# A change to a kernel

A Trainium2 kernel in raw Bass. Each change is traced through the code before it is run; then its result is given, and at the end why.

## The inputs

From the reference program:

~~~python
kernel_name = 'mk_prb_d2_jaxref_r8_d7b606'
~~~

The reference program's inputs, by name, type and shape:

~~~text
L0_attn_x: float32 [16, 512, 128]
L0_attn_wq: float32 [128, 128]
L0_attn_bq: float32 [128]
L0_attn_wk: float32 [32, 128]
L0_attn_bk: float32 [32]
L0_attn_wv: float32 [32, 128]
L0_attn_bv: float32 [32]
L0_attn_wo: float32 [128, 128]
L0_attn_bo: float32 [128]
L0_ffn_norm1_w: float32 [128]
L0_ffn_norm2_w: float32 [128]
L0_ffn_Wq: float32 [128, 128]
L0_ffn_Wdkv: float32 [64, 128]
L0_ffn_Wuk: float32 [128, 64]
L0_ffn_Wuv: float32 [128, 64]
L0_ffn_Wo: float32 [128, 128]
L0_ffn_ln_g: float32 [64]
L0_ffn_ln_b: float32 [64]
L0_ffn_gate_w: float32 [4, 128]
L0_ffn_gate_b: float32 [4]
L0_ffn_W1: float32 [4, 512, 128]
L0_ffn_b1: float32 [4, 512]
L0_ffn_W2: float32 [4, 128, 512]
L0_ffn_b2: float32 [4, 128]
L1_attn_Wq: float32 [128, 128]
L1_attn_bq: float32 [128]
L1_attn_Wk: float32 [128, 8]
L1_attn_bk: float32 [8]
L1_attn_Wv: float32 [128, 8]
L1_attn_bv: float32 [8]
L1_attn_Wo: float32 [128, 128]
L1_attn_bo: float32 [128]
L1_ffn_w_gate: int32 [384, 128]
L1_ffn_w_up: int32 [384, 128]
L1_ffn_w_down: int32 [128, 384]
~~~

## The kernel

This version passes the check below. Parts that the changes do not touch are left out, as marked.

~~~python
from contextlib import ExitStack
import numpy as np
import concourse.bass as bass
from concourse import mybir
# ... lines 5 to 10 stand in the diff
P = 128
BATCH, SEQ, D = 16, 512, 128
TILES = SEQ // P
HEADS, HD = 16, 8
GROUP = 4
# ... lines 16 to 19 left out
VHEADS = {"M": HEADS, "A": 4, "B": 2}
KV0 = 4
# ... lines 22 to 27 stand in the diff
PARTS = 3
PRODUCTS = PARTS * PARTS
# ... lines 30 to 33 left out
KCH = {"M": D, "A": KV0 * HD, "B": HD}
LOWEST = -3.0e38
MASKED = -1.0e30
WCOLS = {}
_at = 0
for _n, _w in (("a_wq", 128), ("a_wk", KCH["A"]), ("a_wv", 32), ("a_wo", 128),
               ("m_wq", 128), ("m_wqs", 128), ("m_wdkv", LATENT), ("m_wo", 128), ("gate", EXPERTS),
               ("b_wq", 128), ("b_wk", KCH["B"]), ("b_wv", HD), ("b_wo", 128)):
# ... lines 42 to 52 stand in the diff
PERIOD = 12
# ... lines 54 to 58 left out
CLUSTERS = {"M": ((0, 4), (4, 8), (8, 10)), "A": ((0, 4), (4, 8), (8, 12), (12, 16)),
            "B": ((0, 4), (4, 8), (8, 12), (12, 16))}
T = dict(x_load=-0.9, x_norm=-0.011, res0=1.0, x_scaled=0.46, turn_xr=0.9, m_q=1.107, split_mq=1.25, m_lat=0.98,
# ... lines 62 to 69 stand in the diff
    "PE": dict(),
# ... lines 71 to 77 stand in the diff
    out = []
    def put(t, name, *args):
        out.append((t + LEAD, len(out), name, args))
# ... lines 81 to 87 left out
    for what in ("xr", "xn"):
# ... lines 89 to 91 left out
    for a in "MAB":
# ... lines 93 to 111 left out
        if a == "M":
            put(e + T["o_proj"] + T["x2_norm"], "x2_norm")
    e0, step = T["e0"], T["step"]
# ... lines 115 to 131 stand in the diff
    put(b0 + T["res1"], "res1_start")
    put(b0 + T["turn_x1"], "turn", "x1")
# ... lines 134 to 141 left out
def ordered(late={}):
    rows = ((t + late.get(name, 0.0), order, name, args) for t, order, name, args in stages())
    return sorted((t % PERIOD, order, name, args, int(t // PERIOD)) for t, order, name, args in rows)
def spare_users(name, *args):
    a, g = (args + (None, None))[:2]
    return {
# ... lines 148 to 150 left out
        "b_q": [("bq_full", 1)], "b_k": [("bk_full", 1)], "b_v": [("bv_ready", 1)],
        "shift_turn": [(f"{a}_nmT", g + 1)] if name == "shift_turn" else [],
# ... lines 153 to 166 stand in the diff
    nc.disable_value_cache = True
    ctx = ExitStack()
    with ctx:
        def sb(name, shape, dt=F32):
            return ctx.enter_context(nc.sbuf_tensor(name, shape, dt))
        def pb(name):
            return ctx.enter_context(nc.psum_tensor(name, [P, 512], F32))
        def sem(name):
            return ctx.enter_context(nc.semaphore(name))
        w = sb("w", [P, WN])
# ... lines 177 to 184 stand in the diff
        ident = sb("ident", [P, P])
# ... lines 186 to 195 left out
        factored = sb("factored", [P, TILES, D])
# ... lines 197 to 200 left out
        r2T = sb("r2T", [P, SEQ])
        acc = sb("acc", [P, TILES, D])
        x1T = sb("x1T", [P, SEQ])
        res1 = sb("res1", [P, TILES, D])
        lat = sb("lat", [P, TILES, LATENT])
        latn = sb("latn", [P, TILES, LATENT])
        latT = sb("latT", [P, SEQ])
# ... lines 208 to 212 left out
        rest = sb("rest", [P, SEQ])
# ... lines 214 to 230 left out
        l1mv = sb("l1mv", [P, TILES, 2])
# ... lines 232 to 249 stand in the diff
                ("xr_T", 1), ("xn_T", 1), ("r2_T", 1), ("x1_T", 1),
                ("mq_ps", 2), ("mk_ps", 2), ("rope_dve", 4), ("mq_full", 1), ("mk_full", 1),
                ("lat_ps", 1), ("lat_copied", 1), ("lat_bn", 1), ("lat_stats", 1), ("lat_rstd", 2),
                ("latn_ready", 1), ("latT_ps", 1), ("latT_ready", 1), ("mv_ps", 1), ("mv_ready", 1),
# ... lines 254 to 267 stand in the diff
        for a in "MBA":
            declare(f"{a}_s1_ps", 64)
# ... lines 270 to 292 left out
        def total(b, name, k=None):
            per = PER[name]
            return (b.i - b.o) * per + (per if k is None else k)
        def last_user(b, turn, key, name, k):
            was = turn.get(key)
            turn[key] = (name, k, b.i - b.o)
            if was is None:
                return []
            n, kk, batch = was
            return [(sig[n], batch * PER[n] + kk)]
        def walk(steps, table=table):
            for i in range(BATCH + LAST):
                for _, _, name, args, o in table:
                    if name in steps and 0 <= i - o < BATCH:
                        steps[name](At(i, o), *args)
        SPARE, SLOT, BANK, BANK2 = {}, {}, {}, {}
        for _, _, name, args, _ in table:
# ... lines 310 to 319 left out
        def rowv(name):
# ... lines 321 to 326 stand in the diff
            return ap.rearrange("p (t d) -> p t d", t=TILES)
# ... lines 328 to 345 left out
        def _(sp):
            for dst, src in ((w, w_all), (wl, w_lat), (vec, v_all), (rot, rope)):
                sp.dma_start(dst[:], src).then_inc(ld_w, 16)
            sp.dma_start(row[:], r_all.partition_broadcast(P)).then_inc(ld_w, 16)
            def load_rest():
                sp.wait_ge(setup_pool, 1)
# ... lines 352 to 361 stand in the diff
                if not b.first:
                    sp.wait_ge(sig["xn_ready"], total(b.prev, "xn_ready"))
                if not b.first:
                    sp.wait_ge(sig["res0_ready"], total(b.prev, "res0_ready"))
                sp.dma_start(xs[:], batch(x, b)).then_inc(sig["x_loaded"], 16)
                if b.first:
                    load_rest()
            def shift_turn(b, a, g):
# ... lines 370 to 376 left out
            def pack(b, s, r):
# ... lines 378 to 386 left out
                if is_q:
                    dst, src = qp[a][r:ROWS1:PRODUCTS], parts["q"][:, r // PARTS, :]
                else:
                    dst, src = kp[a][r:ROWS1:PRODUCTS], parts["k"][0:KCH[a], r % PARTS, :]
                sp.dma_start(dst, src).then_inc(sig[f"{s}_packed"], 16)
            def o_proj(b, a):
# ... lines 393 to 399 stand in the diff
        def _(pe):
            banks = {}
            pe.wait_ge(ld_w, 16 * 5)
            pe.wait_ge(setup_pool, 1)
            turn_bank, turn_pv = {}, {}
            def misc_bank(b, name, k):
                m = SPARE[name, k]
                for s_last, value in last_user(b, turn_bank, m, name, k):
                    pe.wait_ge(s_last, value)
                return misc[m]
            def in_columns(dst, lhsT, rhs, start=True, stop=True):
                for at in range(0, lhsT.shape[1], TILE):
                    n = min(TILE, lhsT.shape[1] - at)
                    ins = pe.matmul(dst[at:at + n], lhsT[:, at:at + n], rhs, start=start, stop=stop,
                                    tile_position=(0, at))
                return ins
# ... lines 416 to 519 left out
            def o_turn(b, a):
# ... lines 521 to 523 left out
            def o_proj(b, a):
# ... lines 525 to 529 left out
            def gate(b):
                m = misc_bank(b, "logits", 1)
                pe.wait_ge(sig["r2_T"], total(b, "r2_T"))
# ... lines 533 to 553 stand in the diff
                    pe.wait_ge(setup_dve, 3)
# ... lines 555 to 557 left out
            def ff_down(b):
                m = misc_bank(b, "res_b", 1)
                pe.wait_ge(sig["ff_hid"], total(b, "ff_hid"))
                for t in range(TILES):
                    for c in range(FCH):
                        ins = in_columns(m[:, P * t:P * t + P], hf[:, c, P * t:P * t + P], wd[:, c, :],
                                         c == 0, c == FCH - 1)
                ins.then_inc(sig["ffd_ps"], 1)
# ... lines 566 to 576 stand in the diff
            def stats(b, src, bns, mvs, chain, done):
                for t in range(TILES):
                    ins = v.bn_stats(bns[:, t, :], src[:, t, :])
                ins.then_inc(sig[chain], 1)
                v.wait_ge(sig[chain], total(b, chain))
# ... lines 582 to 584 left out
            def x_norm(b):
# ... lines 586 to 594 left out
            def x_scaled(b):
                v.wait_ge(sig["x_rstd"], total(b, "x_rstd"))
                if not b.first:
                    v.wait_ge(sig["turned_xn"], total(b.prev, "turned_xn"))
                if not b.first:
                    v.wait_ge(sig["xr_ready"], total(b.prev, "xr_ready"))
                if not b.first:
                    v.wait_ge(sig["x2_ready"], total(b.prev, "x2_ready"))
# ... lines 603 to 609 stand in the diff
                    v.wait_ge(s_last, value)
                normed(factored, acc, l1mv, sq1[:, 1], "x1n_ready")
            def rope_mul(b, s, first, factor):
                for s_last, value in last_user(b, turn_full, s[1], f"{s}_split", 4):
                    v.wait_ge(s_last, value)
# ... lines 615 to 622 left out
            def m_q(b):
                rope_mul(b, "mq", 1, SCALE)
            def m_k(b):
                rope_mul(b, "mk", 3, 1.0)
            def m_lat(b):
# ... lines 628 to 636 left out
            def m_lat_turn(b):
                v.wait_ge(sig["lat_rstd"], total(b, "lat_rstd"))
                if not b.first:
                    v.wait_ge(sig["latT_ps"], total(b.prev, "latT_ps"))
                normed(latn, lat, lmv, lsq[:, 1], "latn_ready")
# ... lines 642 to 647 stand in the diff
            def query(b, s, ps, bias):
                v.wait_ge(sig[ps], total(b, ps, 1))
                for s_last, value in last_user(b, turn_full, s[1], f"{s}_split", 4):
                    v.wait_ge(s_last, value)
# ... lines 652 to 659 left out
            def value(b, a, ps, bias, done):
# ... lines 661 to 664 left out
                src = misc[SPARE[done, 1]][:, 0:TILES * n * HD].rearrange("p (t h d) -> p t h d", t=TILES, d=HD)
# ... lines 666 to 668 left out
                for dst, heads in halves:
                    ins = v.tensor_tensor(dst, src[:, :, heads], bv[:, :, heads], ALU.add)
# ... lines 671 to 713 left out
                    v.tensor_tensor(acc[:], four(m), acc[:], ALU.add).then_inc(sig["gqa_added"], 1)
# ... lines 715 to 718 left out
            def x2_norm(b):
# ... lines 720 to 723 left out
            def gate(b):
# ... lines 725 to 730 left out
                if not b.first:
                    v.wait_ge(sig["one_hot"], total(b.prev, "one_hot"))
                m = misc[SPARE["logits", 1]][:, 0:TILES * EXPERTS].rearrange("p (t e) -> p t e", t=TILES)
                v.tensor_tensor(lg[:], m, rowv("gate_b").unsqueeze(1).broadcast_to([P, TILES, EXPERTS]),
                                       ALU.add).then_inc(sig["logits"], 1)
                v.wait_ge(sig["logits"], total(b, "logits"))
# ... lines 737 to 768 stand in the diff
                    v.wait_ge(sig["x1_rstd"], total(b.prev, "x1_rstd"))
                stats(b, acc, l1bn, l1mv, "x1_bn", "x1_stats")
            def ff_up(b, c):
# ... lines 772 to 780 left out
            def ff_down(b):
# ... lines 782 to 784 left out
            steps = dict(x_norm=x_norm, x_scaled=x_scaled, x1_scaled=x1_scaled, x2_scaled=x2_scaled,
                         m_q=m_q, m_k=m_k, m_lat=m_lat,
# ... lines 787 to 790 left out
                         b_q=lambda b: query(b, "bq", "b_ps", "b_bq"),
# ... lines 792 to 810 stand in the diff
                if what in ("xr", "r2"):
# ... lines 812 to 819 left out
            def x_scaled(b):
                act.wait_ge(sig["xn_ready"], total(b, "xn_ready"))
                for s_last, value in last_user(b, turn_factored, 0, "turned_xr", 1):
                    act.wait_ge(s_last, value)
# ... lines 824 to 830 stand in the diff
                last_user(b, turn_factored, 0, "turned_x1", 1)
            def m_v(b):
# ... lines 833 to 836 left out
                src = misc[SPARE["mv_ready", 1]][:].rearrange("p (n j d) -> p n j d", j=two, d=HD)
                dst = vv["M"][:].rearrange("p t h c -> p (t h) c").rearrange("p (n j) c -> p n j c", j=two)
# ... lines 839 to 842 left out
            def shift_turn(b, a, g):
# ... lines 844 to 848 left out
            def score_exp(b, a, g, u):
                n = UNITS2[a] * g + u
                act.wait_ge(sig[f"{a}_s2_ps"], total(b, f"{a}_s2_ps", n + 1))
                slot = SLOT[a, g, u]
# ... lines 853 to 856 left out
            def out_copy(b, a, g):
                act.wait_ge(sig[f"{a}_pv"], total(b, f"{a}_pv", len(CLUSTERS[a]) * (2 * g + 2)))
                for s_last, value in last_user(b, turn_osb, g % 2, f"{a}_ot_ps", g + 1):
                    act.wait_ge(s_last, value)
                act.activation(osb[:, g % 2, :], pv[0][:], ACT.Copy).then_inc(sig[f"{a}_osb"], 1)
            def o_turn(b, a):
                act.wait_ge(sig[f"{a}_oT_ps"], total(b, f"{a}_oT_ps"))
# ... lines 864 to 882 stand in the diff
                    act.wait_ge(sig["ff_hid"], total(b, "ff_hid", c))
                act.activation(th, misc[SPARE["ff_gate", c + 1]][:], ACT.Tanh, scale=0.5) \
# ... lines 885 to 891 stand in the diff
            turn_nms, turn_parts = {}, {}
# ... lines 893 to 914 left out
            def chain(b, name, k, ins):
                ins.then_inc(sig[name], 1)
                pool.wait_ge(sig[name], total(b, name, k))
# ... lines 918 to 934 left out
                pool.tensor_tensor(res0[:], xs[:], rowv("a_bo").unsqueeze(1).broadcast_to([P, TILES, D]),
                                          ALU.add).then_inc(sig["res0_ready"], 1)
# ... lines 937 to 979 left out
            def x2_norm(b):
# ... lines 981 to 984 left out
                pool.tensor_tensor(acc[:], x2[:], res0[:], ALU.add).then_inc(sig["acc_base"], 1)
# ... lines 986 to 992 left out
                power(sq2[:, 3, :], sq2[:, 2, :]).then_inc(sig["x2_rstd"], 1)
# ... lines 994 to 1000 stand in the diff
                chain(b, "one_hot", 2, pool.tensor_scalar(seen[:, 0, :], e[0], -1.0, 1.0, ALU.mult, ALU.add))
                chain(b, "one_hot", 3, pool.tensor_tensor(o[1], e[1], seen[:, 0, :], ALU.mult))
                chain(b, "one_hot", 4, pool.tensor_tensor(seen[:, 1, :], seen[:, 0, :], o[1], ALU.subtract))
# ... lines 1004 to 1016 stand in the diff
                    pool.wait_ge(sig["x1n_ready"], total(b.prev, "x1n_ready"))
                chain(b, "x1_rstd", 1, pool.tensor_scalar(sq1[:, 0, :], l1mv[:, :, 1], 1.0, 1e-5, ALU.mult, ALU.add))
                power(sq1[:, 1, :], sq1[:, 0, :]).then_inc(sig["x1_rstd"], 1)
            def res1_start(b):
                if not b.first:
                    pool.wait_ge(sig["y_stored"], total(b.prev, "y_stored"))
                pool.tensor_tensor(res1[:], acc[:], rowv("b_bo").unsqueeze(1).broadcast_to([P, TILES, D]),
# ... lines 1024 to 1030 stand in the diff
    import concourse.bacc as bacc
    from concourse.bass_utils import run_bass_kernel_spmd
# ... lines 1033 to 1038 left out
    def attn(n):
        return a["L0_attn_" + n]
    def ffn(n):
        return a["L0_ffn_" + n]
# ... lines 1043 to 1048 left out
    w_all = np.concatenate([cols[n] for n in WCOLS], axis=1)
    w_lat = np.zeros((P, 384), np.float32)
    w_lat[:LATENT] = np.concatenate([ffn("Wuk").T[:, q_at], ffn("Wuk").T[:, swap[q_at]], ffn("Wuv").T], axis=1)
    v_all = np.zeros((P, VN), np.float32)
# ... lines 1053 to 1064 stand in the diff
    inv_freq = (1.0 / 10000.0 ** (np.arange(half, dtype=np.float32) / half)).astype(np.float32)
    angle = np.arange(SEQ, dtype=np.float32)[:, None] * inv_freq[None, :]
    ch = np.arange(D) % HD
# ... lines 1068 to 1081 stand in the diff
~~~

## The check

Each version is built for the chip and then run in the instruction-level simulator with its race detector on. The run must end, and the outputs must be finite and agree with the reference within bounds. A version can fail by a data race, a semaphore race, a deadlock, NaN or inf, wrong values, a read of memory that it has not written, or a refusal by the build. The simulator fills memory that was never written with NaN and refuses most reads of bytes that still belong to an earlier tile.

## Change 1, to the kernel above

~~~diff
--- before.py
+++ after.py
@@ -5,6 +5,7 @@
 F32 = mybir.dt.float32
 BF16 = mybir.dt.bfloat16
 I32 = mybir.dt.int32
+U32 = mybir.dt.uint32
 ALU = mybir.AluOpType
 ACT = mybir.ActivationFunctionType
 AX = mybir.AxisListType
@@ -22,6 +23,24 @@
 LATENT = 64
 EXPERTS, HIDDEN = 4, 512
 HCH = HIDDEN // P
+MOE_TILES = TILES + EXPERTS - 1
+MOE_ROWS = MOE_TILES * P
+WSLOTS, HSLOTS = 3, 3
+XCOLS = {}
+_at = 0
+for _n, _w in (("w1", HIDDEN), ("b1", HCH), ("w2", HCH * D), ("b2", D)):
+    XCOLS[_n] = (_at, _at + _w)
+    _at += _w
+XN = _at
+CCOLS = {}
+_at = 0
+for _n, _w in (("before", P), ("ones", P), ("counts", EXPERTS * TILES), ("below", EXPERTS * EXPERTS),
+               ("places", MOE_TILES * (EXPERTS - 1))):
+    CCOLS[_n] = (_at, _at + _w)
+    _at += _w
+CN = _at
+ROUTE = 12
+TILE_EXPERTS, ROWS_OF = 8, 12
 FF1 = 384
 FCH = FF1 // P
 SCALE = float(HD) ** -0.5
@@ -42,11 +61,11 @@
     WCOLS[_n] = (_at, _at + _w)
     _at += _w
 WN = _at
-VCOLS = {n: i for i, n in enumerate(("a_bq", "a_bk", "norm1", "norm2", "ln_g", "ln_b", "b_bq", "b_bk", "b1"))}
-VN = len(VCOLS) - 1 + EXPERTS * HCH
+VCOLS = {n: i for i, n in enumerate(("a_bq", "a_bk", "norm1", "norm2", "ln_g", "ln_b", "b_bq", "b_bk"))}
+VN = len(VCOLS)
 RCOLS = {}
 _at = 0
-for _n, _w in (("a_bv", 32), ("a_bo", 128), ("gate_b", EXPERTS), ("b2", EXPERTS * D), ("b_bv", HD), ("b_bo", 128)):
+for _n, _w in (("a_bv", 32), ("a_bo", 128), ("gate_b", EXPERTS), ("b_bv", HD), ("b_bo", 128)):
     RCOLS[_n] = (_at, _at + _w)
     _at += _w
 RN = _at
@@ -62,8 +81,9 @@
          m_lat_turn=1.55, m_k=1.727, split_mk=1.85, m_v=1.95, turn_xn=2.262, a_q=2.542, split_aq=2.687, a_k=2.8,
          a_v=3.432, split_ak=3.523, pack=0.4,
          nms=1.15, nmT=1.5, lag=1.986, pv_M=3.37, pv=2.826, out_copy=1.188, out_turn=0.183, o_turn=0.145, o_proj=0.382,
-         x2_norm=0.352, e0=14.564, x2_scaled=-0.769, turn_r2=-0.5, gate=-0.174, step=0.2, down=0.03,
-         b0=0.311, x1_scaled=0.121, res1=0.75, turn_x1=0.513, b_q=0.8, split_bq=0.1, b_k=1.0, split_bk=0.228, b_v=1.19,
+         x2_norm=0.352, e0=14.564, x2_scaled=-0.769, turn_r2=-0.5, gate=-0.174, ranks=0.08, route=0.15, route_step=0.045, scatter=0.75, xp_in=1.2, xp_turn=1.7, weights=0.75, up=2.0, step=0.36, later=0.3,
+         y_out=0.25, gather=0.65, moe_added=1.15, down=0.03,
+         b0=0.06, x1_scaled=0.121, res1=0.75, turn_x1=0.513, b_q=0.8, split_bq=0.1, b_k=1.0, split_bk=0.228, b_v=1.19,
          ff=1.0, ff_down=0.505)
 LATE = {
     "SP": dict(shift_turn=0.03),
@@ -71,7 +91,7 @@
     "DVE": dict(o_proj=0.024, x1_scaled=0.0, m_lat_turn=0.0, x_scaled=-0.056, m_lat=0.0, x1_norm=0.0, x2_norm=0.0,
                 down=0.0, out_turn=0.0, gate=0.0),
     "ACT": dict(turn=0.0, out_copy=0.0, o_turn=0.0, x_scaled=0.0, x2_scaled=0.0, shift_turn=0.017, m_v=0.0, up=-0.01),
-    "POOL": dict(x_norm=0.106, x1_norm=0.184, x2_norm=0.042, m_lat=0.1, gate=0.1, m_q=0.023, m_k=0.05, add_b2=0.0,
+    "POOL": dict(x_norm=0.106, x1_norm=0.184, x2_norm=0.042, m_lat=0.1, gate=0.1, m_q=0.023, m_k=0.05,
                  split=0.0, score_exp=0.0),
 }
 def stages():
@@ -115,17 +135,29 @@
     put(e0 + T["x2_scaled"], "x2_scaled")
     put(e0 + T["turn_r2"], "turn", "r2")
     put(e0 + T["gate"], "gate")
-    t = e0
-    for e in range(EXPERTS):
-        put(e0 + 0.15 * e, "add_b2", e)
-        for c in range(HCH):
-            put(t, "up", e, c)
-            t += step
-            if e and c in (1, 3):
-                put(t - step * 0.5, "down", e - 1, c // 2)
-                t += step
+    put(e0 + T["ranks"], "ranks")
+    for k in range(ROUTE):
+        put(e0 + T["route"] + T["route_step"] * k, "route", k)
+    for t in range(TILES):
+        put(e0 + T["scatter"] + 0.07 * t, "scatter", t)
+    put(e0 + T["xp_in"], "xp_in")
     for half in range(2):
-        put(t + T["down"] * (1 + half), "down", EXPERTS - 1, half)
+        put(e0 + T["xp_turn"] + 0.1 * half, "xp_turn", half)
+    for j in range(MOE_TILES):
+        t = e0 + T["up"] + step * j
+        put(t, "up", j)
+        put(t + T["later"], "down", j)
+        if j < WSLOTS:
+            put(e0 + T["weights"] + 0.02 * j, "weights", j)
+        if j + WSLOTS < MOE_TILES:
+            put(t + T["later"] + 0.2, "weights", j + WSLOTS)
+    t += T["later"]
+    for half in range(2):
+        put(t + T["y_out"] - (1 - half) * 3 * step, "y_out", half)
+    for half in range(TILES):
+        put(t + T["gather"] + 0.07 * half, "gather", half)
+    put(t + T["moe_added"], "moe_added")
+    t += T["moe_added"]
     b0 = t + T["b0"]
     put(b0, "x1_norm")
     put(b0 + T["x1_scaled"], "x1_scaled")
@@ -153,14 +185,14 @@
         "out_turn": [(f"{a}_otok", g + 1)] if name == "out_turn" else [],
         "o_turn": [(f"{a}_oT", 1)], "o_proj": [({"M": "x2_ready", "A": "gqa_added", "B": "y_ready"}.get(a), 1)],
         "gate": [("logits", 1)],
-        "up": [("hid_act" if (HCH * a + g) % 2 else "hid_dve", (HCH * a + g) // 2 + 1)]
-              if name == "up" else [],
-        "down": [("acc_dve", 2 * a + g + 1)] if name == "down" else [],
+        "ranks": [("route", 1)], "xp_turn": [("xpT_ready", a + 1)] if name == "xp_turn" else [],
+        "up": [("hid_act" if a % 2 else "hid_dve", a // 2 + 1)] if name == "up" else [],
+        "down": [("ys", a + 1)] if name == "down" else [],
         "ff_up": [("ff_gate", a + 1), ("ff_hid", a + 1)] if name == "ff_up" else [],
         "ff_down": [("res_b", 1)],
     }.get(name, [])
 LAST = 2
-def kernel_program(nc, x, w_all, w_lat, v_all, r_all, w1, w2, wi_up, wi_down, rope, out):
+def kernel_program(nc, x, w_all, w_lat, v_all, r_all, consts, wx, xq, yq, wi_up, wi_down, rope, out):
     table = ordered()
     assert max(row[4] for row in table) == LAST
     kh = {"M": HEADS, "A": KV0, "B": 1}
@@ -177,8 +209,8 @@
         wl = sb("wl", [P, 384])
         vec = sb("vec", [P, VN])
         row = sb("row", [P, RN])
-        w1s = sb("w1s", [P, EXPERTS * HIDDEN])
-        w2s = sb("w2s", [P, EXPERTS, HCH, D])
+        cst = sb("cst", [P, CN])
+        wxs = sb("wxs", [P, WSLOTS, XN])
         wgu = sb("wgu", [P, 2 * FF1])
         wd = sb("wd", [P, FCH, D])
         rot = sb("rot", [P, 2, SEQ])
@@ -232,18 +264,32 @@
         eq = sb("eq", [P, TILES, EXPERTS])
         seen = sb("seen", [P, 2, TILES])
         oneh = sb("oneh", [P, TILES, EXPERTS])
-        NH = 8
-        hid = sb("hid", [P, NH, SEQ])
-        wi = hid[:, 0:3, :].rearrange("p c n -> p (c n)").bitcast(I32)
-        hf, th = hid[:, 0:FCH, :], hid[:, FCH, :]
+        rk = sb("rk", [P, (TILES + 1) * EXPERTS])
+        over = sb("over", [P, EXPERTS, TILES])
+        whole = sb("whole", [P, EXPERTS])
+        lower = sb("lower", [P, EXPERTS, EXPERTS])
+        first_row = sb("first_row", [P, EXPERTS])
+        past = sb("past", [1, MOE_TILES, EXPERTS - 1])
+        tile_expert = sb("tile_expert", [1, MOE_TILES])
+        tile_expert_i = sb("tile_expert_i", [1, MOE_TILES], I32)
+        row_of = sb("row_of", [P, TILES, EXPERTS])
+        row_at = sb("row_at", [P, TILES])
+        row_at_i = sb("row_at_i", [P, TILES], U32)
+        xp = sb("xp", [P, MOE_TILES, D])
+        xpT = sb("xpT", [P, MOE_ROWS])
+        moe = sb("moe", [P, TILES, D])
+        hid = sb("hid", [P, HSLOTS, HCH, P])
+        hf = sb("hf", [P, FCH, SEQ])
+        th = sb("th", [P, SEQ])[:]
+        wi = hf[:].rearrange("p c n -> p (c n)").bitcast(I32)
         bank = [pb(f"bank_{i}") for i in range(BANKS)]
         s1 = s2 = misc = bank
         pv = [pb(f"pv_{i}") for i in range(NPV)]
         sig, PER = {}, {}
         def declare(name, per):
             sig[name], PER[name] = sem(name), per
-        ld_w, ld_moe, ld_int, minus_set, setup_dve, setup_pool, pool_chain = (
-            sem(n) for n in ("ld_w", "ld_moe", "ld_int", "minus_set", "setup_dve", "setup_pool", "pool_chain"))
+        ld_w, ld_const, ld_zero, ld_int, minus_set, setup_dve, setup_pool, pool_chain = (
+            sem(n) for n in ("ld_w", "ld_const", "ld_zero", "ld_int", "minus_set", "setup_dve", "setup_pool", "pool_chain"))
         for name, per in (
                 ("x_loaded", 16), ("x_bn", 1), ("x_stats", 1), ("x_rstd", 7), ("xn_ready", 1), ("xr_ready", 1),
                 ("res0_ready", 1), ("turned_xr", 1), ("turned_xn", 1), ("turned_r2", 1), ("turned_x1", 1),
@@ -254,14 +300,17 @@
                 ("a_ps", 3), ("aq_full", 1), ("ak_full", 1), ("av_ready", 1),
                 ("b_ps", 3), ("bq_full", 1), ("bk_full", 1), ("bv_ready", 1),
                 ("x2_ready", 1), ("x2_bn", 1), ("x2_stats", 1), ("x2_rstd", 4), ("r2_ready", 1),
-                ("gate_ps", 1), ("logits", 1), ("top", 1), ("ties", 1), ("one_hot", 7), ("acc_base", 1 + EXPERTS),
-                ("b2_term", EXPERTS),
-                ("up_ps", 16), ("hid_act", 8), ("hid_dve", 8), ("down_ps", 8), ("acc_dve", 8),
+                ("gate_ps", 1), ("logits", 1), ("top", 1), ("ties", 1), ("one_hot", 7), ("acc_base", 1),
+                ("ranks_ps", 1), ("route", ROUTE), ("r2_out", 16 * TILES), ("xp_loaded", 16), ("xpT_ps", 2), ("xpT_ready", 2),
+                ("up_ps", MOE_TILES), ("hid_act", MOE_TILES // 2), ("hid_dve", (MOE_TILES + 1) // 2),
+                ("down_ps", MOE_TILES), ("ys", MOE_TILES), ("y_out", 32), ("moe_in", 16 * TILES), ("acc_dve", 1),
                 ("gqa_added", 1), ("x1_bn", 1), ("x1_stats", 1), ("x1_rstd", 2), ("x1n_ready", 1), ("res1_ready", 1),
                 ("ff_ps", 2 * FCH), ("tanh_done", FCH), ("ff_gate", FCH), ("ff_hid", FCH), ("ffd_ps", 1),
                 ("res_b", 1),
                 ("y_ready", 1), ("y_stored", 16)):
             declare(name, per)
+        for slot in range(WSLOTS):
+            declare(f"weights_{slot}", 16 * len(range(slot, MOE_TILES, WSLOTS)))
         for s in ("mq", "mk", "aq", "ak", "bq", "bk"):
             declare(f"{s}_split", 4)
             declare(f"{s}_packed", 16 * PRODUCTS)
@@ -321,6 +370,10 @@
             return row[:, RCOLS[name][0]:RCOLS[name][1]]
         def vcol(name, n=P, k=0):
             return vec[0:n, VCOLS[name] + k:VCOLS[name] + k + 1]
+        def const(name):
+            return cst[:, CCOLS[name][0]:CCOLS[name][1]]
+        def expert(j, name):
+            return wxs[:, j % WSLOTS, XCOLS[name][0]:XCOLS[name][1]]
         def spread(ap, n):
             return ap.unsqueeze(2).broadcast_to([ap.shape[0], ap.shape[1], n])
         def four(ap):
@@ -352,10 +405,35 @@
                 for a in "MAB":
                     sp.dma_start(kp[a][SHIFT:ROWS2], minus[:].unsqueeze(1).broadcast_to([2, kh[a], SEQ])) \
                         .then_inc(minus_set, 16)
-                for dst, src in ((w1s, w1), (w2s, w2)):
-                    sp.dma_start(dst[:], src).then_inc(ld_moe, 16)
+                sp.dma_start(cst[:], consts).then_inc(ld_const, 16)
+                for at in (0, MOE_TILES - TILES):
+                    sp.dma_start(rows(xq)[:, at:at + TILES, :], latT[:].rearrange("p (t d) -> p t d", t=TILES)) \
+                        .then_inc(ld_zero, 16)
+                    sp.wait_ge(ld_zero, 16 * (1 + bool(at)))
                 sp.dma_start(wi[:, 0:2 * FF1], wi_up).then_inc(ld_int, 16)
                 sp.dma_start(wi[:, 2 * FF1:3 * FF1], wi_down).then_inc(ld_int, 16)
+            turn_weights = {}
+            def rows(ap):
+                return ap.rearrange("(t p) d -> p t d", p=P)
+            def xp_in(b):
+                sp.wait_ge(sig["r2_out"], total(b, "r2_out"))
+                if not b.first:
+                    sp.wait_ge(sig["y_out"], total(b.prev, "y_out"))
+                sp.dma_start(xp[:], rows(xq)).then_inc(sig["xp_loaded"], 16)
+            def weights(b, j):
+                slot = j % WSLOTS
+                sp.wait_ge(sig["route"], total(b, "route", TILE_EXPERTS))
+                for s_last, value in last_user(b, turn_weights, slot, "ys", j + 1):
+                    sp.wait_ge(s_last, value)
+                e = sp.value_load(tile_expert_i[0:1, j:j + 1], min_val=0, max_val=EXPERTS - 1)
+                sp.dma_start(wxs[:, slot, :], wx[bass.ds(e, 1)].rearrange("a p n -> p (a n)")) \
+                    .then_inc(sig[f"weights_{slot}"], 16)
+            def y_out(b, half):
+                first, end = ((0, TILES), (TILES, MOE_TILES))[half]
+                sp.wait_ge(sig["ys"], total(b, "ys", end))
+                if not b.first:
+                    sp.wait_ge(sig["moe_in"], total(b.prev, "moe_in"))
+                sp.dma_start(rows(yq)[:, first:end, :], xp[:, first:end, :]).then_inc(sig["y_out"], 16)
             def batch(ap, b):
                 return ap[b.i - b.o].rearrange("(t p) d -> p t d", p=P)
             def x_load(b):
@@ -393,7 +471,8 @@
                 if a == "B":
                     sp.wait_ge(sig["y_ready"], total(b, "y_ready"))
                     sp.dma_start(batch(out, b), res1[:]).then_inc(sig["y_stored"], 16)
-            walk({"x_load": x_load, "shift_turn": shift_turn, "pack": pack, "o_proj": o_proj},
+            walk({"x_load": x_load, "shift_turn": shift_turn, "pack": pack, "o_proj": o_proj,
+                  "xp_in": xp_in, "weights": weights, "y_out": y_out},
                  ordered(LATE["SP"]))
             sp.wait_ge(sig["y_stored"], 16 * BATCH)
         @block.tensor
@@ -533,21 +612,42 @@
                 for t in range(TILES):
                     ins = in_columns(m[:, EXPERTS * t:EXPERTS * t + EXPERTS], r2T[:, P * t:P * t + P], wc("gate"))
                 ins.then_inc(sig["gate_ps"], 1)
-            def up(b, e, c):
-                n = HCH * e + c
-                if b.first and n == 0:
-                    pe.wait_ge(ld_moe, 16 * 2)
-                m = misc_bank(b, "hid_act" if n % 2 else "hid_dve", n // 2 + 1)
-                in_columns(m[:], w1s[:, P * n:P * n + P], r2T[:]).then_inc(sig["up_ps"], 1)
-            def down(b, e, half):
-                m = misc_bank(b, "acc_dve", 2 * e + half + 1)
-                pe.wait_ge(sig["hid_act"], total(b, "hid_act", 2 * e + 2))
-                pe.wait_ge(sig["hid_dve"], total(b, "hid_dve", 2 * e + 2))
-                for t in range(2 * half, 2 * half + 2):
-                    for c in range(HCH):
-                        ins = in_columns(m[:, P * (t % 2):P * (t % 2) + P],
-                                         hid[:, (HCH * e + c) % NH, P * t:P * t + P], w2s[:, e, c, :],
-                                         c == 0, c == HCH - 1)
+            def ranks(b):
+                if b.first:
+                    pe.wait_ge(ld_const, 16)
+                m = misc_bank(b, "route", 1)
+                pe.wait_ge(sig["one_hot"], total(b, "one_hot"))
+                chosen = oneh[:].rearrange("p t e -> p (t e)")
+                n = TILES * EXPERTS
+                in_columns(m[:, 0:n], const("before"), chosen, True, False)
+                for t in range(1, TILES):
+                    in_columns(m[:, EXPERTS * t:n], const("ones"), chosen[:, 0:n - EXPERTS * t], False, t == TILES - 1)
+                for t in range(TILES):
+                    ins = in_columns(m[:, n:n + EXPERTS], const("ones"), chosen[:, EXPERTS * t:EXPERTS * t + EXPERTS],
+                                     t == 0, t == TILES - 1)
+                ins.then_inc(sig["ranks_ps"], 1)
+            def xp_turn(b, half):
+                m = misc_bank(b, "xpT_ready", half + 1)
+                pe.wait_ge(sig["xp_loaded"], total(b, "xp_loaded"))
+                for t in range(TILES if half == 0 else MOE_TILES - TILES):
+                    ins = pe.transpose(m[:, P * t:P * t + P], xp[:, TILES * half + t, :], ident[:])
+                ins.then_inc(sig["xpT_ps"], 1)
+            def up(b, j):
+                m = misc_bank(b, "hid_act" if j % 2 else "hid_dve", j // 2 + 1)
+                pe.wait_ge(sig["xpT_ready"], total(b, "xpT_ready", 1 if j < TILES else 2))
+                slot = f"weights_{j % WSLOTS}"
+                pe.wait_ge(sig[slot], total(b, slot, 16 * (j // WSLOTS + 1)))
+                for c in range(HCH):
+                    ins = in_columns(m[:, P * c:P * c + P], expert(j, "w1")[:, P * c:P * c + P],
+                                     xpT[:, P * j:P * j + P])
+                ins.then_inc(sig["up_ps"], 1)
+            def down(b, j):
+                m = misc_bank(b, "ys", j + 1)
+                hidden = "hid_act" if j % 2 else "hid_dve"
+                pe.wait_ge(sig[hidden], total(b, hidden, j // 2 + 1))
+                for c in range(HCH):
+                    ins = in_columns(m[:, 0:D], hid[:, j % HSLOTS, c, :], expert(j, "w2")[:, D * c:D * c + D],
+                                     c == 0, c == HCH - 1)
                 ins.then_inc(sig["down_ps"], 1)
             def ff_up(b, c):
                 if b.first and c == 0:
@@ -566,11 +666,12 @@
             steps = dict(turn=turn, m_q=m_q, m_lat=m_lat, m_lat_turn=m_lat_turn, m_k=m_k, m_v=m_v,
                          a_q=a_q, a_k=a_k, a_v=a_v, b_q=b_q, b_k=b_k, b_v=b_v, score_max=score_max,
                          shift_turn=shift_turn, score_exp=score_exp, probs_v=probs_v, out_turn=out_turn,
-                         o_turn=o_turn, o_proj=o_proj, gate=gate, up=up, down=down, ff_up=ff_up, ff_down=ff_down)
+                         o_turn=o_turn, o_proj=o_proj, gate=gate, ranks=ranks, xp_turn=xp_turn, up=up, down=down, ff_up=ff_up, ff_down=ff_down)
             walk(steps, ordered(LATE["PE"]))
         @block.vector
         def _(v):
             turn_mx, turn_full, turn_otok, turn_factored = {}, {}, {}, {}
+            turn_hid = {}
             v.memset(half_neg[:], -0.5).then_inc(setup_dve, 1)
             v.wait_ge(ld_w, 16 * 5)
             v.wait_ge(setup_pool, 1)
@@ -603,7 +704,7 @@
                 normed(xn, xs, mv[:, 0], sq[:, 1], "xn_ready")
                 last_user(b, turn_factored, 0, "turned_xr", 1)
             def x2_scaled(b):
-                last_user(b, turn_factored, 0, "turned_r2", 1)
+                last_user(b, turn_factored, 0, "r2_out", 16 * TILES)
             def x1_scaled(b):
                 v.wait_ge(sig["x1_rstd"], total(b, "x1_rstd"))
                 for s_last, value in last_user(b, turn_factored, 0, "turned_x1", 1):
@@ -642,6 +743,8 @@
                 v.wait_ge(sig["latT_ps"], total(b, "latT_ps"))
                 if not b.first:
                     v.wait_ge(sig["mv_ps"], total(b.prev, "mv_ps"))
+                if b.first:
+                    v.wait_ge(ld_zero, 16 * 2)
                 v.tensor_scalar(latT[0:LATENT, :], misc[SPARE["latT_ready", 1]][0:LATENT, :],
                                        vcol("ln_g", LATENT), vcol("ln_b", LATENT), ALU.mult, ALU.add) \
                                            .then_inc(sig["latT_ready"], 1)
@@ -737,32 +840,67 @@
                 v.tensor_reduce(lmax[:], lg[:], AX.X, ALU.max).then_inc(sig["top"], 1)
                 v.wait_ge(sig["top"], total(b, "top"))
                 v.tensor_tensor(eq[:], lg[:], spread(lmax[:], EXPERTS), ALU.is_equal).then_inc(sig["ties"], 1)
-            def up(b, e, c):
-                n = HCH * e + c
-                if n % 2:
+            def route(b, k):
+                if k == 0:
+                    v.wait_ge(sig["ranks_ps"], total(b, "ranks_ps"))
+                else:
+                    v.wait_ge(sig["route"], total(b, "route", k))
+                four_of = [P, EXPERTS, EXPERTS]
+                if k == 0:
+                    ins = v.tensor_copy(rk[:], misc[SPARE["route", 1]][:, 0:(TILES + 1) * EXPERTS])
+                elif k == 1:
+                    ins = v.tensor_tensor(over[:], spread(rk[:, TILES * EXPERTS:], TILES),
+                                          const("counts").rearrange("p (e j) -> p e j", e=EXPERTS), ALU.is_gt)
+                elif k == 2:
+                    ins = v.tensor_reduce(whole[:], over[:], AX.X, ALU.add)
+                elif k == 3:
+                    ins = v.tensor_tensor(lower[:], whole[:].unsqueeze(1).broadcast_to(four_of),
+                                          const("below").rearrange("p (e f) -> p e f", e=EXPERTS), ALU.mult)
+                elif k == 4:
+                    ins = v.tensor_reduce(first_row[:], lower[:], AX.X, ALU.add)
+                elif k == 5:
+                    ins = v.tensor_tensor(past[:], first_row[0:1, 1:EXPERTS].unsqueeze(1)
+                                          .broadcast_to([1, MOE_TILES, EXPERTS - 1]),
+                                          const("places")[0:1].rearrange("p (j e) -> p j e", j=MOE_TILES), ALU.is_le)
+                elif k == 6:
+                    ins = v.tensor_reduce(tile_expert[:], past[:], AX.X, ALU.add)
+                elif k == 7:
+                    if not b.first:
+                        for slot in range(WSLOTS):
+                            v.wait_ge(sig[f"weights_{slot}"], total(b.prev, f"weights_{slot}"))
+                    ins = v.tensor_copy(tile_expert_i[:], tile_expert[:])
+                elif k == 8:
+                    ins = v.tensor_tensor(row_of[:], rk[:, 0:TILES * EXPERTS].rearrange("p (t e) -> p t e", t=TILES),
+                                          first_row[:].unsqueeze(1).broadcast_to([P, TILES, EXPERTS]), ALU.add)
+                elif k == 9:
+                    ins = v.tensor_tensor(row_of[:], row_of[:], oneh[:], ALU.mult)
+                elif k == 10:
+                    ins = v.tensor_reduce(row_at[:], row_of[:], AX.X, ALU.add)
+                else:
+                    if not b.first:
+                        v.wait_ge(sig["moe_in"], total(b.prev, "moe_in"))
+                    ins = v.tensor_copy(row_at_i[:], row_at[:])
+                ins.then_inc(sig["route"], 1)
+            def up(b, j):
+                last = last_user(b, turn_hid, j % HSLOTS, "down_ps", j + 1)
+                if j % 2:
                     return
-                if b.first and n == 0:
-                    v.wait_ge(setup_dve, 3)
-                if not b.first and n == 0:
-                    v.wait_ge(sig["ffd_ps"], total(b.prev, "ffd_ps"))
-                v.wait_ge(sig["up_ps"], total(b, "up_ps", n + 1))
-                if not b.first or e > 1:
-                    v.wait_ge(sig["down_ps"], total(b, "down_ps", 2 * e - 2))
-                v.tensor_scalar(hid[:, n % NH, :], misc[SPARE["hid_dve", n // 2 + 1]][:],
-                                       vcol("b1", k=n), 0.0, ALU.add, ALU.max).then_inc(sig["hid_dve"], 1)
-            def down(b, e, half):
-                n = 2 * e + half
-                v.wait_ge(sig["down_ps"], total(b, "down_ps", n + 1))
-                v.wait_ge(sig["acc_base"], total(b, "acc_base"))
-                if not b.first or n > 1:
-                    v.wait_ge(sig["acc_dve"], total(b, "acc_dve", n - 1))
-                m = misc[SPARE["acc_dve", n + 1]]
-                for j in range(2):
-                    t = 2 * half + j
-                    ins = v.scalar_tensor_tensor(out=acc[:, t, :], in0=m[:, P * j:P * j + P],
-                                                 scalar=oneh[:, t, e:e + 1], in1=acc[:, t, :],
-                                                 op0=ALU.mult, op1=ALU.add)
-                ins.then_inc(sig["acc_dve"], 1)
+                v.wait_ge(sig["up_ps"], total(b, "up_ps", j + 1))
+                for s_last, value in last:
+                    v.wait_ge(s_last, value)
+                m = misc[SPARE["hid_dve", j // 2 + 1]]
+                for c in range(HCH):
+                    ins = v.tensor_scalar(hid[:, j % HSLOTS, c, :], m[:, P * c:P * c + P], expert(j, "b1")[:, c:c + 1],
+                                          0.0, ALU.add, ALU.max)
+                ins.then_inc(sig["hid_dve"], 1)
+            def down(b, j):
+                v.wait_ge(sig["down_ps"], total(b, "down_ps", j + 1))
+                v.tensor_tensor(xp[:, j, :], misc[SPARE["ys", j + 1]][:, 0:D], expert(j, "b2"), ALU.add) \
+                    .then_inc(sig["ys"], 1)
+            def moe_added(b):
+                v.wait_ge(sig["moe_in"], total(b, "moe_in"))
+                v.wait_ge(sig["gqa_added"], total(b, "gqa_added"))
+                v.tensor_tensor(acc[:], acc[:], moe[:], ALU.add).then_inc(sig["acc_dve"], 1)
             def x1_norm(b):
                 v.wait_ge(sig["acc_dve"], total(b, "acc_dve"))
                 if not b.first:
@@ -792,19 +930,20 @@
                          b_k=lambda b: key(b, "bk", "b_ps", "b_bk", KCH["B"]),
                          b_v=lambda b: value(b, "B", "b_ps", "b_bv", "bv_ready"),
                          score_max=score_max, out_turn=out_turn, o_proj=o_proj,
-                         x2_norm=x2_norm, gate=gate, up=up, down=down,
+                         x2_norm=x2_norm, gate=gate, route=route, up=up, down=down, moe_added=moe_added,
                          x1_norm=x1_norm, ff_up=ff_up, ff_down=ff_down)
             walk(steps, ordered(LATE["DVE"]))
         @block.scalar
         def _(act):
             turn_probs, turn_osb, turn_oT, turn_nmT, turn_factored = {}, {}, {}, {}, {}
+            turn_hid = {}
             act.wait_ge(ld_w, 16 * 5)
             act.wait_ge(setup_pool, 1)
             def turn(b, what):
                 dst = {"xn": xnT, "x1": x1T, "xr": xrT, "r2": r2T}[what]
                 act.wait_ge(sig["turned_" + what], total(b, "turned_" + what))
                 for reader in {"xn": ("a_ps",), "x1": ("b_ps", "ff_ps"),
-                               "xr": ("mq_ps", "lat_ps"), "r2": ("up_ps",)}[what]:
+                               "xr": ("mq_ps", "lat_ps"), "r2": ("gate_ps",)}[what]:
                     if not b.first:
                         act.wait_ge(sig[reader], total(b.prev, reader))
                 src = misc[SPARE[what + "_T", 1]][:]
@@ -824,7 +963,7 @@
                 scaled(xn, sq[:, 6], "xr_ready")
             def x2_scaled(b):
                 act.wait_ge(sig["x2_rstd"], total(b, "x2_rstd"))
-                for s_last, value in last_user(b, turn_factored, 0, "turned_r2", 1):
+                for s_last, value in last_user(b, turn_factored, 0, "r2_out", 16 * TILES):
                     act.wait_ge(s_last, value)
                 scaled(x2, sq2[:, 3], "r2_ready")
             def x1_scaled(b):
@@ -864,19 +1003,25 @@
                 for s_last, value in last_user(b, turn_oT, 0, f"{a}_o_ps", 1):
                     act.wait_ge(s_last, value)
                 act.activation(oT[:], misc[SPARE[f"{a}_oT", 1]][:], ACT.Copy).then_inc(sig[f"{a}_oT"], 1)
-            def up(b, e, c):
-                n = HCH * e + c
-                if n % 2 == 0:
+            def xp_turn(b, half):
+                act.wait_ge(sig["xpT_ps"], total(b, "xpT_ps", half + 1))
+                if not b.first:
+                    act.wait_ge(sig["up_ps"], total(b.prev, "up_ps"))
+                first, end = ((0, SEQ), (SEQ, MOE_ROWS))[half]
+                act.activation(xpT[:, first:end], misc[SPARE["xpT_ready", half + 1]][:, 0:end - first], ACT.Identity,
+                               scale=vcol("norm2")).then_inc(sig["xpT_ready"], 1)
+            def up(b, j):
+                last = last_user(b, turn_hid, j % HSLOTS, "down_ps", j + 1)
+                if j % 2 == 0:
                     return
-                if b.first and n == 1:
-                    act.wait_ge(setup_dve, 3)
-                if not b.first and n == 1:
-                    act.wait_ge(sig["ffd_ps"], total(b.prev, "ffd_ps"))
-                act.wait_ge(sig["up_ps"], total(b, "up_ps", n + 1))
-                if not b.first or e > 1:
-                    act.wait_ge(sig["down_ps"], total(b, "down_ps", 2 * e - 2))
-                act.activation(hid[:, n % NH, :], misc[SPARE["hid_act", n // 2 + 1]][:], ACT.Relu,
-                                      bias=vcol("b1", k=n)).then_inc(sig["hid_act"], 1)
+                act.wait_ge(sig["up_ps"], total(b, "up_ps", j + 1))
+                for s_last, value in last:
+                    act.wait_ge(s_last, value)
+                m = misc[SPARE["hid_act", j // 2 + 1]]
+                for c in range(HCH):
+                    ins = act.activation(hid[:, j % HSLOTS, c, :], m[:, P * c:P * c + P], ACT.Relu,
+                                         bias=expert(j, "b1")[:, c:c + 1])
+                ins.then_inc(sig["hid_act"], 1)
             def ff_up(b, c):
                 act.wait_ge(sig["ff_ps"], total(b, "ff_ps", 2 * c + 1))
                 if not b.first or c:
@@ -885,7 +1030,7 @@
                     .then_inc(sig["tanh_done"], 1)
             walk(dict(turn=turn, x_scaled=x_scaled, x2_scaled=x2_scaled, x1_scaled=x1_scaled,
                            m_v=m_v, shift_turn=shift_turn,
-                           score_exp=score_exp, out_copy=out_copy, o_turn=o_turn, up=up,
+                           score_exp=score_exp, out_copy=out_copy, o_turn=o_turn, xp_turn=xp_turn, up=up,
                            ff_up=ff_up), ordered(LATE["ACT"]))
         @block.gpsimd
         def _(pool):
@@ -994,7 +1139,7 @@
             def gate(b):
                 pool.wait_ge(sig["ties"], total(b, "ties"))
                 if not b.first:
-                    pool.wait_ge(sig["acc_dve"], total(b.prev, "acc_dve"))
+                    pool.wait_ge(sig["route"], total(b.prev, "route"))
                 e = [eq[:, :, n] for n in range(EXPERTS)]
                 o = [oneh[:, :, n] for n in range(EXPERTS)]
                 chain(b, "one_hot", 1, pool.tensor_scalar(o[0], e[0], 1.0, 0.0, ALU.mult, ALU.add))
@@ -1004,13 +1149,23 @@
                 chain(b, "one_hot", 5, pool.tensor_tensor(o[2], e[2], seen[:, 1, :], ALU.mult))
                 chain(b, "one_hot", 6, pool.tensor_tensor(seen[:, 0, :], seen[:, 1, :], o[2], ALU.subtract))
                 chain(b, "one_hot", 7, pool.tensor_tensor(o[3], e[3], seen[:, 0, :], ALU.mult))
-            def add_b2(b, n):
-                if n == 0:
-                    pool.wait_ge(sig["gqa_added"], total(b, "gqa_added"))
-                picked = four(rest[:])
-                b2 = rowv("b2")[:, D * n:D * n + D].unsqueeze(1).broadcast_to([P, TILES, D])
-                chain(b, "b2_term", n + 1, pool.tensor_tensor(picked, b2, spread(oneh[:, :, n], D), ALU.mult))
-                chain(b, "acc_base", n + 2, pool.tensor_tensor(acc[:], acc[:], picked, ALU.add))
+            def scatter(b, t):
+                if t == 0:
+                    pool.wait_ge(sig["route"], total(b, "route", ROWS_OF))
+                    if b.first:
+                        pool.wait_ge(ld_zero, 16 * 2)
+                    else:
+                        pool.wait_ge(sig["xp_loaded"], total(b.prev, "xp_loaded"))
+                pool.indirect_dma_start(xq, bass.IndirectOffsetOnAxis(ap=row_at_i[:, t:t + 1], axis=0),
+                                        factored[:, t, :], None).then_inc(sig["r2_out"], 16)
+            def gather(b, t):
+                if t == 0:
+                    pool.wait_ge(sig["y_out"], total(b, "y_out"))
+                    if not b.first:
+                        pool.wait_ge(sig["acc_dve"], total(b.prev, "acc_dve"))
+                pool.indirect_dma_start(moe[:, t, :], None, yq,
+                                        bass.IndirectOffsetOnAxis(ap=row_at_i[:, t:t + 1], axis=0)) \
+                    .then_inc(sig["moe_in"], 16)
             def x1_norm(b):
                 pool.wait_ge(sig["x1_stats"], total(b, "x1_stats"))
                 if not b.first:
@@ -1024,7 +1179,7 @@
                                           ALU.add).then_inc(sig["res1_ready"], 1)
             walk(dict(x_norm=x_norm, m_lat=m_lat, m_q=lambda b: rotated(b, "mq", 2),
                             m_k=lambda b: rotated(b, "mk", 4), split=split, shift_split=shift_split,
-                            score_exp=score_exp, x2_norm=x2_norm, gate=gate, add_b2=add_b2,
+                            score_exp=score_exp, x2_norm=x2_norm, gate=gate, scatter=scatter, gather=gather,
                             x1_norm=x1_norm, res0_start=res0_start, res1_start=res1_start),
                  ordered(LATE["POOL"]))
 def kernel(**inputs):
@@ -1053,12 +1208,20 @@
     for n, src in (("a_bq", attn("bq")[q_at]), ("a_bk", attn("bk")[k_at["A"]]), ("norm1", ffn("norm1_w")), ("norm2", ffn("norm2_w")),
                    ("ln_g", ffn("ln_g")), ("ln_b", ffn("ln_b")), ("b_bq", l1("bq")[q_at]), ("b_bk", l1("bk")[k_at["B"]])):
         v_all[:len(src), VCOLS[n]] = src
-    v_all[:, VCOLS["b1"]:] = ffn("b1").reshape(EXPERTS * HCH, P).T
-    rows = {"a_bv": attn("bv"), "a_bo": attn("bo"), "gate_b": ffn("gate_b"), "b2": ffn("b2").reshape(-1),
+    rows = {"a_bv": attn("bv"), "a_bo": attn("bo"), "gate_b": ffn("gate_b"),
             "b_bv": l1("bv"), "b_bo": l1("bo")}
     r_all = np.concatenate([rows[n] for n in RCOLS])
-    w1 = ffn("W1").transpose(2, 0, 1).reshape(D, EXPERTS * HIDDEN)
-    w2 = ffn("W2").transpose(2, 0, 1).reshape(HCH, P, EXPERTS, D).transpose(1, 2, 0, 3)
+    wx = np.concatenate([
+        ffn("W1").transpose(0, 2, 1), ffn("b1").reshape(EXPERTS, HCH, P).transpose(0, 2, 1),
+        ffn("W2").reshape(EXPERTS, D, HCH, P).transpose(0, 3, 2, 1).reshape(EXPERTS, P, HCH * D),
+        np.broadcast_to(ffn("b2")[:, None, :], (EXPERTS, P, D))], axis=2)
+    at, row = np.arange(P), np.arange(EXPERTS)
+    consts = np.concatenate([
+        (at[:, None] < at[None, :]).astype(np.float32), np.ones((P, P), np.float32),
+        np.broadcast_to(np.tile(P * np.arange(TILES), EXPERTS).astype(np.float32), (P, EXPERTS * TILES)),
+        np.broadcast_to((P * (row[None, :] < row[:, None])).astype(np.float32).reshape(-1), (P, EXPERTS * EXPERTS)),
+        np.broadcast_to(np.repeat(P * np.arange(MOE_TILES), EXPERTS - 1).astype(np.float32),
+                        (P, MOE_TILES * (EXPERTS - 1)))], axis=1)
     wi_up = np.concatenate([a["L1_ffn_w_gate"].T, a["L1_ffn_w_up"].T], axis=1)
     wi_down = a["L1_ffn_w_down"].T.reshape(FCH, P, D).transpose(1, 0, 2).reshape(P, FF1)
     half = HD // 2
@@ -1068,14 +1231,15 @@
     cos, sin = np.cos(angle).T[ch % half], np.sin(angle).T[ch % half]
     sin = sin * np.where(ch < half, -1.0, 1.0)[:, None]
     rope = np.stack([cos[q_at], sin[q_at]], axis=1).astype(np.float32)
-    nc = bacc.Bacc("TRN2", target_bir_lowering=False, num_devices=1)
+    nc = bacc.Bacc("TRN2", target_bir_lowering=False, num_devices=1, dynamic_dma_scratch_size=4096)
     arrays, args = {}, []
     for name, arr in (("x", attn("x")), ("w_all", w_all), ("w_lat", w_lat), ("v_all", v_all), ("r_all", r_all),
-                      ("w1", w1), ("w2", w2), ("wi_up", wi_up), ("wi_down", wi_down), ("rope", rope)):
+                      ("consts", consts), ("wx", wx), ("wi_up", wi_up), ("wi_down", wi_down), ("rope", rope)):
         arr = np.ascontiguousarray(arr)
         arrays[name] = arr
         args.append(nc.dram_tensor(name, arr.shape, mybir.dt.from_np(arr.dtype), kind="ExternalInput").ap())
     args.append(nc.dram_tensor("out", (BATCH, SEQ, D), F32, kind="ExternalOutput").ap())
+    args[7:7] = [nc.dram_tensor(name, (MOE_ROWS, D), F32).ap() for name in ("xq", "yq")]
     kernel_program(nc, *args)
     r = run_bass_kernel_spmd(nc, [arrays], core_ids=[0])
     return r.results[0]["out"]
~~~

### Trace

1. The diff, in order.
   - Constants: `MOE_TILES` = 7, `MOE_ROWS` = 896, `XN` = 512+4+512+128 = 1156, `CN` = 309. The b1 and b2 columns leave `vec` and `row`.
   - Schedule: `add_b2` goes; `ranks`, `route`, `scatter`, `xp_in`, `xp_turn`, `weights`, `y_out`, `gather` and `moe_added` arrive.
   - `spare_users`: new PSUM releases. Buffers: `w1s`, `w2s` and the 8-slot `hid` become `cst`, `wxs`, `xp`, `xpT`, `moe`, a 3-slot `hid`, `hf` and `th`.
   - Semaphores: new ones, plus `weights_0..2`.
   - SP: zero fill of `xq`, dynamic weight loads, `xp_in`, `y_out`.
   - PE: rank matmuls, transposes, up and down per row tile. DVE: routing chain, hidden, `ys`, `moe_added`. ACT: `xp_turn`, up. Pool: scatter and gather.
   - Host: `wx`, `consts`, the DRAM tensors `xq` and `yq`, a smaller DMA scratch.

2. Argument order. `args` holds x, w_all, w_lat, v_all, r_all, consts, wx (seven), then wi_up, wi_down, rope, out. `args[7:7]` inserts xq and yq, matching the new signature.

3. Schedule: is `LAST` still 2? `e0` is 14.564; the last `up` is at e0+2.0+2.16, its `down` 0.3 later, and `moe_added` 1.15 later, so b0 is about 20.23. It was 14.564+4.4+0.311 = 19.28. Moving the steps placed from b0 by 0.96 leaves them inside the second period on the printed figures; the attention loop is left out.

4. Rank arithmetic. `before[k,m]` = k<m, so the first matmul counts earlier tokens in a tile. The t=1 matmul adds tiles 0..2 into columns 4..15, t=2 adds tiles 0..1 into 8..15, t=3 adds tile 0 into 12..15. Those columns were written by the first matmul, so flag-free writes accumulate. Does the total's `t == 0` start harm them? The Trainium skill's PSUM page says a first matmul clears bits over the bank, not data. The first group is finished, so its sums stay.

5. Routing values. `over[e,j]` compares the count with 128j; `whole` is the tile count; `below` gives 128 times the whole tiles of lower experts. Four ceilings over 512 tokens total at most 7 tiles, so rows stay below 896. `tile_expert` counts first rows of experts 1..3 not above 128j, range 0..3, as `value_load` declares. The `places` index j*3+e agrees with `np.repeat`. Each step k≥1 waits `route` at k, closing every DVE read-after-write.

6. `oneh` and `row_at_i` reuse. Pool `gate` waits the previous batch's full `route`, which follows `ranks_ps` and step 9, the two readers. Step 11 waits the previous `moe_in` before overwriting the indices; gathers follow scatters through `y_out`. Closed.

7. Zero fill. `at` = 0 covers tiles 0..3, `at` = 3 covers 3..6; tile 3 is written twice, with `sp.wait_ge(ld_zero, 16)` between. Pool waits 32 before scattering, and DVE waits 32 before its first `latT` write. `rows` is defined below `load_rest`, but before `walk` calls it. Who zeroes `latT`? The setup memsets are left out; `sp.wait_ge(setup_pool, 1)` precedes the read. Nothing printed contradicts it.

8. Scatter source. Can Pool read `factored` too early? `route` 12 descends from `ranks_ps`, `one_hot`, `ties`, `logits`, `gate_ps`, `r2_T` and the r2 transposes that read it. Can it be overwritten too early? DVE and ACT both record `("r2_out", 64)` as user; `x1_scaled` therefore waits for 64 per batch. Four DMAs share the semaphore, but only the full count is waited for, which is what the skill's DMA page demands. Closed.

9. The scatters themselves. Four indirect writes of `xq` are in flight with no waits between them. Do they overlap? Within an expert ranks differ, and experts begin at separate 128-row multiples, so all 512 rows are distinct. The actual bytes are disjoint. How far a detector resolves run-time indices is not printed.

10. `xq` and `xp` cycle. `xp_in` waits `r2_out` at 64(b+1), and `y_out` at 32b. The next scatter waits `xp_loaded`. `down(j)` overwrites `xp[:, j]` after `down_ps`, itself after `xpT_ready` 1 or 2, hence after the transposes read it. `y_out` covers tiles 0..3 after `ys` 4 and 4..6 after `ys` 7; all `yq` rows exist before the gather. `y_out` also waits the previous `moe_in`.

11. Weight slots. j = 0, 3, 6 use slot 0: 48 increments per batch, PE waits 16, 32, 48. Load 3 waits `ys` 1, after every reader of tile 0: w1, b1, w2, b2. Batch 1's j=0 waits `ys` 7. `route` step 7 waits all previous weight loads before changing `tile_expert_i`. Could load 3's increments satisfy the wait for 16? It is issued only after tile 0 has passed that wait.

12. Hidden slots. `turn_hid` is updated for every j on both engines before the parity return. j=3 waits `down_ps` 1; batch 1 j=0 waits `down_ps` 7. Even tiles give 4 `hid_dve`, odd tiles 3 `hid_act`, agreeing with the declarations. PE order is up0, down0 at +0.3, up1 at +0.36, without a cycle; weight j+3 is issued at +0.5, before up(j+3) at +1.08.

13. Removed waits. The old `up` waited `setup_dve` 3 and previous `ffd_ps`, guarding the alias with `wi` and `hf`. Now `hf` alone aliases `wi`; PE `ff_up` still waits `setup_dve` 3, and hidden writes follow its output. For the previous batch's `hf` readers, DVE's own `ff_down`, whose body is left out, consumes `ffd_ps`'s product earlier in its program. `th` still waits `ff_hid`.

14. Accumulator. `acc_base` shrinks to 1; `moe_added` waits `gqa_added` and all of `moe_in`, `x1_norm` waits `acc_dve` 1. The gather waits the previous `acc_dve` before rewriting `moe`.

15. Layouts and PSUM. `w1` is [D, hidden] as lhsT, `w2` [hidden, D] as rhs; ACT reads 384 columns for the second half, exactly three transposes. Releases use the same keys as `misc_bank`. `r2T` is now read only by `gate`, and ACT waits `gate_ps`. Pool touches no PSUM.

16. Space. About 32 KiB of w1s, w2s and old hid and 2 KiB of b2 leave; wxs 13.5, xp 3.5, xpT 3.5, moe 2, hid 6, hf 6, th 2, cst 1.2 KiB arrive, near 38. Growth is around 4 KiB, beside a scratch argument set to 4096; the total cannot be formed.

17. Weighing: no printed line gives a certain fault. The riskiest new access is the unordered scatter group into `xq`, closed by distinct rows and the full-count `r2_out` wait. Residual doubt lies in the unseen `latT` setup and in treatment of indirect writes. The forecast is a pass.

Verdict before the run: it passes the check (chance of passing: 70 in 100).

### Result

The version passed the check.

## Why change 1 passed

A near version failed with a data race:

~~~text
RaceCondition: Single-core race (core 0)
WRITE(latT) without proper synchronization with prior op READ(latT) that updates ld_zero to 32, but this WRITE only waited on ld_zero >= 0. The prior op is SDMA packets on HWDGE queue of SP (qSPDynamicHW) engines 0,1,2,3,4,5,6,7,8,9,10,11,12,13,14,15 (#11 on engine 0).
Prior Instruction I-65 :  SP DMACopy wait:S[ld_zero]>=16 out=[dt.float32@xq_set+49152:[[128, 128], [16384, 4], [1, 128]]] in=[dt.float32@latT_set:[[512, 128], [128, 4], [1, 128]]] queue=qSPDynamicHW mode=Copy oob_is_err=True cce_op=AluOpType.bypass single_packet=False ant_dge_precooked=True  update:S[ld_zero]+=16
[cut]
~~~

From that version to this one:

~~~diff
--- before.py
+++ after.py
@@ -82,6 +82,6 @@
          a_v=3.432, split_ak=3.523, pack=0.4,
          nms=1.15, nmT=1.5, lag=1.986, pv_M=3.37, pv=2.826, out_copy=1.188, out_turn=0.183, o_turn=0.145, o_proj=0.382,
-         x2_norm=0.352, e0=14.564, x2_scaled=-0.769, turn_r2=-0.5, gate=-0.174, ranks=0.08, route=0.15, route_step=0.045, scatter=0.75, xp_in=1.08, xp_turn=1.4, weights=0.72, up=1.6, step=0.42, later=0.3,
-         y_out=0.25, gather=0.5, moe_added=0.9, down=0.03,
+         x2_norm=0.352, e0=14.564, x2_scaled=-0.769, turn_r2=-0.5, gate=-0.174, ranks=0.08, route=0.15, route_step=0.045, scatter=0.75, xp_in=1.2, xp_turn=1.7, weights=0.75, up=2.0, step=0.36, later=0.3,
+         y_out=0.25, gather=0.65, moe_added=1.15, down=0.03,
          b0=0.06, x1_scaled=0.121, res1=0.75, turn_x1=0.513, b_q=0.8, split_bq=0.1, b_k=1.0, split_bk=0.228, b_v=1.19,
          ff=1.0, ff_down=0.505)
@@ -744,4 +744,6 @@
                 if not b.first:
                     v.wait_ge(sig["mv_ps"], total(b.prev, "mv_ps"))
+                if b.first:
+                    v.wait_ge(ld_zero, 16 * 2)
                 v.tensor_scalar(latT[0:LATENT, :], misc[SPARE["latT_ready", 1]][0:LATENT, :],
                                        vcol("ln_g", LATENT), vcol("ln_b", LATENT), ALU.mult, ALU.add) \
~~~

The place where it could most easily have broken is `latT`, which gained a second job. At setup SP copies it to `xq` as zeros with two DMAs that increment `ld_zero` by 16 each. In the first batch DVE's `m_lat_turn` writes `latT[0:LATENT, :]`.

SP's own `sp.wait_ge(ld_zero, ...)` holds SP back, not DVE. The other waits printed in `m_lat_turn` (`lat_rstd`, `latT_ps`, and `mv_ps` after the first batch) do not count those DMAs.

This version adds, for `b.first`, `v.wait_ge(ld_zero, 16 * 2)` before the write. 32 is the full count of both DMAs, so both reads of `latT` have ended.

The near version lacks that wait. Its message names exactly this pair: a WRITE of `latT` that "only waited on ld_zero >= 0" against SP's DMACopy I-65, which reads `latT` and brings `ld_zero` to 32. The other differing hunk only moves schedule times.

The deciding rule is in the message: the write must be properly synchronized with the reading DMA, and a wait for the count that this DMA brings, made directly or through a chain of waits, does that. The Trainium skill's DMA page agrees that only the full count shows a DMA finished. On a chip the same overwrite could put latent values into `xq` in place of zeros (not run).

The trace in hindsight. The forecast was right. Step 7 decided it: "DVE waits 32 before its first `latT` write" is the line that the near version lacks. Step 17 nevertheless ranked the scatter group as riskiest and, about `latT`, doubted only the unseen setup.

Step 12 is loose: "weight j+3 is issued at +0.5, before up(j+3) at +1.08" gives the planned times in `put` correctly, but issue also waits for `ys`.

Step 13 rests on the left-out `ff_down` body, step 3 on the left-out attention rows, and step 7's zeroing on left-out setup. Step 16 formed no total. The pass settles the space and the period count, and, for the simulator, the scatters' overlap.

To carry over. When a change lets a setup DMA read a buffer that another engine later writes, check that the writing engine waits, directly or through a chain of waits, for that DMA's full semaphore count before its first write; the issuing engine's wait alone does not order the other one.
